# A change to a kernel

A Trainium2 kernel in raw Bass. Each change is traced through the code before it is run; then its result is given, and at the end why.

## The inputs

From the reference program:

~~~python
kernel_name = 'mk_seq_preln_d1_jaxref_r4_a006e2'
~~~

The reference program's inputs, by name, type and shape:

~~~text
L0_attn_x: float32 [2, 2048, 256]
L0_attn_wq: float32 [256, 256]
L0_attn_bq: float32 [256]
L0_attn_wk: float32 [256, 256]
L0_attn_bk: float32 [256]
L0_attn_wv: float32 [256, 256]
L0_attn_bv: float32 [256]
L0_attn_wo: float32 [256, 256]
L0_attn_bo: float32 [256]
L0_attn_w3d: float32 [3, 256]
L0_attn_b3d: float32 [3]
L0_ffn_gate_w: float32 [8, 256]
L0_ffn_gate_bias: float32 [8]
L0_ffn_w1: float32 [8, 256, 256]
L0_ffn_w3: float32 [8, 256, 256]
L0_ffn_w2: float32 [8, 256, 256]
L0_ffn_sw1: float32 [512, 256]
L0_ffn_sw3: float32 [512, 256]
L0_ffn_sw2: float32 [256, 512]
~~~

## The kernel

This version passes the check below. Parts that the changes do not touch are left out, as marked.

~~~python
import concourse.bass as bass
from concourse import mybir
from contextlib import ExitStack
P = 128
NB, S, D = 2, 2048, 256
NT = NB * S // P
TB = S // P
GT = 4
GB = TB // GT
KC = D // P
NX, TOPK = 8, 2
XW = D + NX
PW = 4 + NX
MW = XW + PW
VW = 2 * XW + 2
TRI = sum(S - P * k for k in range(TB))
KR = 32
NR = P
# ... lines 19 to 24 left out
NE = 8
NG = NT // GT
NS = 512
MC = NS // P
NSLOT = NT * TOPK + NX - 1
N_CHOSEN = 19
RW = D + 6
MEAN, RSTD, FIRST, HOME, W1, DW = range(D, RW)
NYS = 4
# ... lines 34 to 44 left out
def wide_tile(T, i):
    return flat(T[:, bass.ds(i, 1), 0:XW])
def flat(ap):
    return ap.rearrange("p a n -> p (a n)")
def tile_of(T, i):
    return flat(T[:, bass.ds(i, 1), 0:D])
def attention_and_experts(nc, x, wv, bv, woT, bo, w3dT, b3d, gateT, gate_bias, wT, sw13T, sw2T, out):
# ... lines 52 to 57 left out
    outer = ExitStack()
    X = outer.enter_context(nc.sbuf_tensor("X", [P, NT, XW], f32))
    st1 = outer.enter_context(nc.sbuf_tensor("st1", [P, NT, 6], f32))
# ... lines 61 to 72 stand in the diff
        wmv = sb("wmv", [P, KC, 2])
        M_hi = sb("M_hi", [P, KC, MW], f32r)
# ... lines 75 to 78 left out
        shift = sb("shift", [P, XW])
# ... lines 80 to 87 left out
        mv = sb("mv", [P, TB, 2])
        std = sb("std", [P, TB])
        rstd = sb("rstd", [P, TB])
        VO = sb("VO", [P, TB, VW], f32r)
# ... lines 92 to 97 left out
        terms = sb("terms", [P, TB, 9])
        t3 = sb("t3", [P, TB, 3])
# ... lines 100 to 112 stand in the diff
                return first.enter_context(nc.sbuf_tensor(name, shape, f32))
            wv_raw = early("wv_raw", [P, KC, D])
            woT_raw = early("woT_raw", [P, KC, D])
# ... lines 116 to 122 left out
        bank = [ctx.enter_context(nc.psum_tensor(f"a_bank{i}", [P, 512], f32)) for i in range(8)]
# ... lines 124 to 126 left out
        w3_ps, reach_ps = bank[3][:, 0:PW], bank[3][:, PW:PW + 3]
        wo_ps, wog_ps = bank[6], bank[7][:, 0:KC * NX]
        P_ps = bank[4][:, 0:GT * PW].rearrange("p (t c) -> p t c", t=GT)
# ... lines 130 to 135 stand in the diff
        s_wo = sem("s_wo")
        s_w3 = sem("s_w3")
# ... lines 138 to 143 left out
        s_wor = sem("s_wor")
        s_wog = sem("s_wog")
# ... lines 146 to 151 stand in the diff
        s_Mps = sem("s_Mps")
        s_const = sem("s_const")
# ... lines 154 to 161 left out
        s_std = sem("s_std")
        s_rstd = sem("s_rstd")
        s_T = sem("s_T")
        s_xth = sem("s_xth")
        s_xtl = sem("s_xtl")
        s_vps = [sem(f"s_vps{i}") for i in range(2)]
        s_pps = sem("s_pps")
        s_voh = sem("s_voh")
# ... lines 170 to 183 left out
        s_q = sem("s_q")
# ... lines 185 to 191 left out
        s_eb = sem("s_eb")
        s_acc = sem("s_acc")
        s_rd = sem("s_rd")
        s_x1 = sem("s_x1")
# ... lines 196 to 203 left out
        blocks = [(Q, kt) for Q in range(GB) for kt in range(GT * Q + GT)]
        NBLK = len(blocks)
# ... lines 206 to 225 left out
        def _(sp):
# ... lines 227 to 233 left out
            for i in range(0, NSLOT, 9):
                w = min(9, NSLOT - i)
                sp.dma_start(xs_p[:, i:i + w, :], blank[:, :].unsqueeze(1).to_broadcast([P, w, RW]))\
                  .then_inc(s_zero, 16)
            sp.wait_ge(s_zero, 128)
# ... lines 239 to 244 stand in the diff
            pool.memset(part[:, :], 0.0).then_inc(s_const, 1)
            pool.memset(eps_col[:, :], EPS).then_inc(s_const, 1)
            pool.memset(mean_of[:, :], 1.0 / D).then_inc(s_const, 1)
            pool.memset(w3_raw[:, :, 3:4], 0.0).then_inc(s_const, 1)
            pool.memset(one_zero[:, :, 0], 1.0).then_inc(s_const, 1)
            pool.memset(one_zero[:, :, 1], 0.0).then_inc(s_const, 1)
            pool.memset(blank[:, :], 0.0).then_inc(s_const, 1)
            pool.iota(no_row[:, :], pattern=[[P, NSLOT]], base=TOPK * NT * P, channel_multiplier=1,
                      allow_small_or_imprecise_dtypes=True).then_inc(s_const, 1)
            pool.wait_ge(s_const, 9)
            pool.memset(blank[:, FIRST:FIRST + 1], -1.0).then_inc(s_const, 1)
            pool.affine_select(out=ident[:, :], in_=ident[:, :], compare_op=ALU.not_equal, fill=1.0, base=0,
                               pattern=[[-1, P]], channel_multiplier=1).then_inc(s_const, 1)
            for b in range(NB):
# ... lines 259 to 264 left out
                if b == 0:
# ... lines 266 to 270 left out
                    for k in range(2):
                        pool.tensor_copy(bv_all[:, k, :, :], bv_col[:, k, :].unsqueeze(2).to_broadcast([P, KC, P]))\
# ... lines 273 to 279 stand in the diff
                    pool.wait_ge(s_e2, b * NBLK + sq_blocks.index((kt // GT, kt)) + 1 + NQ)
                    pool.affine_select(out=blk, in_=blk, compare_op=ALU.is_ge, fill=1.0e30, base=0,
                                       pattern=[[1, P]], channel_multiplier=-1).then_inc(s_diag, 1)
                    pool.wait_ge(s_diag, 2 * (b * TB + kt) + 1)
                    pool.affine_select(out=blk, in_=blk, compare_op=ALU.not_equal, fill=0.0, base=0,
                                       pattern=[[1, P]], channel_multiplier=-1).then_inc(s_diag, 1)
# ... lines 286 to 291 left out
                if b == 0:
                    pool.wait_ge(s_c, 1)
                    pool.wait_ge(s_bo, 16)
                    pool.tensor_tensor(shift[:, 0:D], shift[:, 0:D], bo_all[:, :], ALU.add).then_inc(s_shift, 1)
                    pool.wait_ge(s_shift, 1)
# ... lines 297 to 306 stand in the diff
                if b == 0:
                    pool.wait_ge(s_f, N_POS)
                group_shift(2)
                if b > 0:
                    group_shift(3)
                for kt in range(half):
# ... lines 313 to 324 stand in the diff
            act.dma_start(woT_raw[:, :, :], woT.rearrange("(c p) n -> p c n", c=KC)).then_inc(s_wo, 16)
            act.dma_start(w3_raw[:, :, 0:3], w3dT.rearrange("(c p) n -> p c n", c=KC)).then_inc(s_w3, 16)
# ... lines 327 to 333 left out
            for b in range(NB):
# ... lines 335 to 338 left out
                def group_hi(g):
                    for c in range(KC):
                        act.wait_ge(s_T, KC * (b * GB + g) + c + 1)
                        act.activation(XT_hi[:, g % 2, c, :], T_ps[g % 2][c][:, :], ACT.Copy).then_inc(s_xth, 1)
# ... lines 343 to 409 left out
                for half in halves:
# ... lines 411 to 419 left out
                    for Q in half:
                        for kt in range(GT * Q + GT):
                            blk = block_of(Q, kt)[0]
                            act.activation(blk, blk, ACT.Exp, scale=-SCALE).then_inc(s_exp, 1)
                            if n - AHEAD >= N_HI_POOL:
                                high_part(n - AHEAD)
# ... lines 426 to 432 stand in the diff
            dve.sem_inc(s_vol, GT)
            dve.sem_inc(s_e2, NQ)
            dve.sem_inc(s_x1, 2 * GT)
# ... lines 436 to 443 left out
            def first_statistics(g):
# ... lines 445 to 448 left out
                for t in range(g * GT, g * GT + GT):
                    dve.wait_ge(s_st, t + 1)
                    dve.bn_aggr(mv[:, t, :], st[:, t, :]).then_inc(s_mv, 1)
            def over_std(b, g0, n):
                tiles = slice(g0 * GT, (g0 + n) * GT)
                dve.wait_ge(s_std, b * GB + g0 + n)
# ... lines 455 to 461 stand in the diff
                    dve.tensor_tensor(XT_lo[:, g % 2, c, :], T_ps[g % 2][c][:, :],
                                      XT_hi[:, g % 2, c, :].bitcast(f32), ALU.subtract).then_inc(s_xtl, 1)
            dve.wait_ge(s_const, 11)
            dve.tensor_copy(VO[:, :, XW:XW + 2], one_zero[:, :, :]).then_inc(s_M, 1)
# ... lines 466 to 510 left out
            for b in range(NB):
# ... lines 512 to 608 left out
                def finish(Q, j):
# ... lines 610 to 619 left out
                    dve.wait_ge(s_xc, t + 1)
                    dve.scalar_tensor_tensor(out=wide_tile(X, t), in0=O_ps[Q % 2][j][:, 0:XW], scalar=rden[:, j:j + 1],
# ... lines 622 to 627 stand in the diff
                    if b + 1 < NB and 0 <= n - N_STAT <= TB:
                        statistics(b + 1, n - N_STAT)
                    if Q > 0 and kt < GT - 1:
# ... lines 631 to 640 stand in the diff
        @block.tensor
        def _(pe):
            pe.sem_inc(s_eb, NE)
            pe.wait_ge(s_const, 11)
            def group_transpose(b, g):
                G = b * GB + g
                pe.wait_ge(s_x[g], 16 * b + 16)
                for c in range(KC):
                    pe.wait_ge(s_xtl, KC * G + c + 1)
                    for j in range(GT):
                        mm = pe.transpose(T_ps[g % 2][c][:, j * P:(j + 1) * P],
                                          X[:, G * GT + j, c * P:(c + 1) * P], ident[:, :])
                    mm.then_inc(s_T, 1)
            def positions(b):
                g = GB - 1
                G = b * GB + g
# ... lines 657 to 665 left out
            def values(b, g, tiles):
                G = b * GB + g
# ... lines 668 to 722 left out
            for b in range(NB):
# ... lines 724 to 763 left out
                first = len(halves[0])
                need = {(0, 0): 2, (1, 0): 3, (1, GT): 4, (2, 0): 6, (2, 2 * GT): 7, (3, 3 * GT): 8}
                for n, (Q, kt) in enumerate(sq_blocks):
# ... lines 767 to 774 left out
                    pe.matmul(Q_ps[n % NQ][:, 0:w], KTl[0:NR, key], QT[0:NR, q0:q0 + w], start=False, stop=True)\
                      .then_inc(s_q, 1)
                    if Q == first - 1 and N_FIRST + kt < len(TURNS):
                        turn(N_FIRST + kt)
                for n, (Q, kt) in enumerate(blocks):
# ... lines 780 to 785 stand in the diff
                    q0 = max(kt, GT * Q)
                    for qt in range(q0, GT * Q + GT):
                        j = qt - GT * Q
                        if kt == 0:
                            pe.wait_ge(s_x1, b * TB + GT * Q + j + 1)
# ... lines 791 to 795 left out
                        mm = pe.matmul(O_ps[Q % 2][j][:, 0:XW + 2], E_lo[:, n % NE, cols], VO[:, kt, 0:XW + 2],
                                       start=False, stop=(kt == qt))
                        if kt == qt and j < GT - 1:
                            mm.then_inc(s_acc, 1)
                    mm.then_inc(s_eb, 1)
    with ExitStack() as ctx:
        def sb(name, shape, dt=f32):
# ... lines 803 to 811 stand in the diff
        pick = [sb(f"pick{k}", [P, NT, NX]) for k in range(TOPK)]
        tmp = sb("tmp", [P, NT, NX])
        chosen = sb("chosen", [P, NT, NX], bf16)
        red = sb("red", [P, NT])
        red2 = sb("red2", [P, NT])
        biased = sb("biased", [P, NT, NX])
# ... lines 818 to 824 stand in the diff
        home = sb("home", [P, NSLOT])
# ... lines 826 to 851 stand in the diff
            with nc.sbuf_tensor("W_lo", [P, KC, NX, 3 * D], f32r) as W_lo:
# ... lines 853 to 889 stand in the diff
        s_T = sem("f_T")
        s_xth = sem("f_xth")
        s_xtl = sem("f_xtl")
        s_g = sem("f_g")
        s_u = sem("f_u")
        s_sg = sem("f_sg")
        s_hf = sem("f_hf")
        s_hh = sem("f_hh")
        s_hl = sem("f_hl")
        s_hu = sem("f_hu")
        s_z = sem("f_z")
        s_zf = sem("f_zf")
        s_r = sem("f_r")
        s_ex = sem("f_ex")
        s_cnt = sem("f_cnt")
        s_slot = sem("f_slot")
# ... lines 906 to 909 left out
        s_wr = sem("f_wr")
        s_wrh = sem("f_wrh")
# ... lines 912 to 924 left out
        s_yst = [sem(f"f_yst{i}") for i in range(NYS)]
        s_yg = [sem(f"f_yg{g}") for g in range(NG)]
        s_meta = sem("f_meta")
        s_mt = sem("f_mt")
        s_y = sem("f_y")
# ... lines 930 to 935 stand in the diff
        def group_to_add(n):
            return {2: [0], 3: [1], 4: [2], 5: [3, 4], 6: [5], 7: [6]}.get(n - MC * HALF, [])
        def pairs_to_add(n):
            return {1: [0], 2: [1], 3: [2], 4: [3, 4], 5: [5], 6: [6], 7: [7]}.get(n - MC * HALF, [])
        def rows_back(v):
            return 16 * len(range(v, NSLOT, NYS))
        block = ctx.enter_context(nc.Block())
        @block.sync
# ... lines 944 to 951 stand in the diff
            sp.wait_ge(s_T, KC * HALF)
            for g in range(NG):
                sp.wait_ge(s_sc[g], 16 * TOPK * GT)
            for k in range(4):
                sp.dma_start(XS[:, k, :], xs_p[:, k, :]).then_inc(s_xs[k], 16)
# ... lines 957 to 962 left out
            for g in range(NG):
                for k in range(TOPK):
                    sp.dma_start(YG[:, g * GT:(g + 1) * GT, k, :],
                                 ys_p[:, k * NT + g * GT:k * NT + (g + 1) * GT, :]).then_inc(s_yg[g], 16)
            for g in range(NG):
                for t in range(g * GT, g * GT + GT):
                    sp.wait_ge(s_y, t + 1)
                    sp.dma_start(out_v[:, t, :], X[:, t, 0:D]).then_inc(s_out, 16)
# ... lines 971 to 1000 stand in the diff
                                        in_=X[:, t, 0:RW], in_offset=None).then_inc(s_sc[t // GT], 16)
            pool.wait_ge(s_home, 1)
            pool.wait_ge(s_slot, 1)
# ... lines 1004 to 1027 left out
            for i in range(NSLOT):
# ... lines 1029 to 1032 left out
                pool.indirect_dma_start(out=ys, out_offset=bass.IndirectOffsetOnAxis(ap=to_row[:, i:i + 1], axis=0),
                                        in_=YS[:, i % NYS, :], in_offset=None).then_inc(s_yst[i % NYS], 16)
# ... lines 1035 to 1041 stand in the diff
                    act.wait_ge(s_T, KC * G + c + 1)
                    act.activation(XT_hi[:, place(G), c, :], T_ps[c][:, :], ACT.Copy).then_inc(s_xth, 1)
# ... lines 1044 to 1048 left out
            def chunk_hi(n):
                act.wait_ge(s_hf, n + 1)
                if n >= 2:
                    act.wait_ge(s_hu, n - 1)
                act.activation(h_hi[:, n % 2, :], hf[:, n % 2, :], ACT.Copy).then_inc(s_hh, 1)
            def shared(groups):
                for G in groups:
# ... lines 1056 to 1075 stand in the diff
                act.activation(hT_hi[:, v, :, :], HT_ps[v][:, 0:D].rearrange("p (c n) -> p c n", c=KC), ACT.Copy)\
                   .then_inc(s_hTh, 1)
            def silu(i, v):
                act.wait_ge(s_s1, i + 1)
                act.activation(sr[:, v, :], S_ps[v][:, 0:D], ACT.Silu).then_inc(s_sr, 1)
# ... lines 1081 to 1100 left out
            group_hi(HALF)
            for v in range(NYS):
                act.wait_ge(s_yst[v], rows_back(v))
# ... lines 1104 to 1110 stand in the diff
            def normalised(out, t):
                return dve.tensor_scalar(out, tile_of(X, t), flat(mv[:, bass.ds(t, 1), 0:1]), rstd[:, bass.ds(t, 1)],
                                         ALU.subtract, ALU.mult)
            def group_xn(G):
                for j in range(GT):
                    normalised(XN[:, place(G), j, :], G * GT + j).then_inc(s_xn, 1)
            def group_lo(G):
                for c in range(KC):
# ... lines 1119 to 1124 stand in the diff
                ins.then_inc(s_r, 1)
                dve.wait_ge(s_r, step[0])
            def over_e(ap):
                return ap[:, :].unsqueeze(2).to_broadcast([P, NT, NX])
# ... lines 1129 to 1170 stand in the diff
            done(dve.tensor_scalar(n_i[:, :], upto[:, :, NT - 1], float(P - 1), None, ALU.add))
            done(dve.tensor_scalar(n_j[:, :], n_i[:, :], P.bit_length() - 1, None, ALU.logical_shift_right))
# ... lines 1173 to 1175 left out
            done(dve.tensor_tensor(base[:, :], ends[:, :], n_f[:, :], ALU.subtract))
            done(dve.tensor_scalar(base[:, :], base[:, :], float(P), None, ALU.mult))
# ... lines 1178 to 1184 stand in the diff
                done(dve.tensor_reduce(red[:, :], tmp[:, :, :], AX.X, ALU.add))
                dve.tensor_copy(slot[k][:, :], red[:, :]).then_inc(s_slot, 1)
# ... lines 1187 to 1205 left out
            def add_shared(G, z):
                if z == 0:
                    dve.wait_ge(s_z, G + 1)
                else:
                    dve.wait_ge(s_hu, MC * G + MC)
                dve.wait_ge(s_sc[G], 16 * TOPK * GT)
                xz = X[:, G * GT + 2 * z:G * GT + 2 * z + 2, 0:D]
                dve.tensor_tensor(xz, xz, Z_ps[z][:, :].rearrange("p (t n) -> p t n", t=2), ALU.add).then_inc(s_zf, 1)
# ... lines 1214 to 1225 stand in the diff
                            for g in group_to_add(n):
# ... lines 1227 to 1246 stand in the diff
            shared(range(HALF))
            def hidden_lo(i, v):
# ... lines 1249 to 1288 left out
        def _(pe):
# ... lines 1290 to 1293 left out
            def group_transpose(G):
                pe.wait_ge(s_xn, GT * G + GT)
                for c in range(KC):
                    pe.wait_ge(s_xtl, N_XTL + KC * (G - 1) + c + 1)
                    for j in range(GT):
                        mm = pe.transpose(T_ps[c][:, j * P:(j + 1) * P], XN[:, place(G), j, c * P:(c + 1) * P],
                                          ident[:, :])
                    mm.then_inc(s_T, 1)
# ... lines 1302 to 1312 left out
            def outputs(n):
                G, m = n // MC, n % MC
                pe.wait_ge(s_hl, n + 1)
                for j in range(GT):
# ... lines 1317 to 1319 left out
                    mm = three(Z_ps[j // 2][:, (j % 2) * D:(j % 2 + 1) * D], h_hi[:, n % 2, tok],
# ... lines 1321 to 1325 left out
            def shared(groups, ahead):
                for G in groups:
                    for n in range(MC * G, MC * G + MC):
                        if n not in ahead:
# ... lines 1330 to 1348 stand in the diff
            pe.wait_ge(s_zf, 2 * HALF)
            expert_reg = [pe.alloc_register(f"expert{q}") for q in range(4)]
# ... lines 1351 to 1355 left out
            def transpose_tokens(i, v, slot4, k4):
                pe.wait_ge(s_sn, i + 1)
                pe.wait_ge(s_xsl, i + 1)
                for c in range(KC):
                    mm = pe.transpose(XT_ps[v][:, c * P:(c + 1) * P], XSN[:, i % 2, c * P:(c + 1) * P], ident[:, :])
# ... lines 1361 to 1421 left out
~~~

## The check

Each version is built for the chip and then run in the instruction-level simulator with its race detector on. The run must end, and the outputs must be finite and agree with the reference within bounds. A version can fail by a data race, a semaphore race, a deadlock, NaN or inf, wrong values, a read of memory that it has not written, or a refusal by the build. The simulator fills memory that was never written with NaN and refuses most reads of bytes that still belong to an earlier tile. The race detector takes semaphore waits and drains, with what follows from them, as order. Queue order serves between TensorE's matmuls and transposes, except in the row-tile case below; on another engine it does not order a compute instruction's write after an earlier compute instruction's read, whatever the distance. It also counts as data races, when nothing orders them, two engines on one PSUM bank and 32-partition quadrant, reads included; two matmuls from different row tiles of one tiling mode into one bank and quadrant; and two Pool instructions in which different Q7 cores both read or both write the same 16 partitions, the cores being counted from each operand's start partition. A wait on an engine's compute instruction covers its earlier compute instructions. Most reads of SBUF or PSUM bytes last written under another tensor's name are refused, padding included.

## Change 1, to the kernel above

~~~diff
--- before.py
+++ after.py
@@ -61,12 +61,40 @@
     mv1 = outer.enter_context(nc.sbuf_tensor("mv1", [P, NT, 2], f32))
     ident = outer.enter_context(nc.sbuf_tensor("ident", [P, P], f32))
     eps_col = outer.enter_context(nc.sbuf_tensor("eps_col", [P, 1], f32))
+    std1 = outer.enter_context(nc.sbuf_tensor("std1", [P, NT], f32))
+    rstd1 = outer.enter_context(nc.sbuf_tensor("rstd1", [P, NT], f32))
     table = outer.enter_context(nc.sbuf_tensor("table", [P, 1], f32))
+    before = outer.enter_context(nc.sbuf_tensor("before", [P, P], bf16))
+    ones_b = outer.enter_context(nc.sbuf_tensor("ones_b", [P, P], bf16))
+    one8 = outer.enter_context(nc.sbuf_tensor("one8", [P, NX], f32))
+    keep = outer.enter_context(nc.sbuf_tensor("keep", [P, NX, NT], f32))
+    rank = outer.enter_context(nc.sbuf_tensor("rank", [P, NX], f32))
+    tile_id = outer.enter_context(nc.sbuf_tensor("tile_id", [P, NSLOT], f32))
+    with ExitStack() as first:
+        XT_hi = first.enter_context(nc.sbuf_tensor("XT_hi", [P, 2, KC, GT * P], f32r))
+        XT_lo = first.enter_context(nc.sbuf_tensor("XT_lo", [P, 2, KC, GT * P], f32r))
+    with ExitStack() as first:
+        QT = first.enter_context(nc.sbuf_tensor("QT", [P, S], f32r))
+        KTh = first.enter_context(nc.sbuf_tensor("KTh", [P, S], f32r))
+        KTl = first.enter_context(nc.sbuf_tensor("KTl", [P, S], f32r))
+    def whole_and_low(name, shape):
+        with nc.sbuf_tensor(name + "_raw", shape, f32) as raw:
+            pass
+        return raw, outer.enter_context(nc.sbuf_tensor(name + "_lo", shape, f32r))
+    sw13_hi = outer.enter_context(nc.sbuf_tensor("sw13_hi", [P, KC, 2 * NS], f32r))
+    sw13_raw, sw13_lo = whole_and_low("sw13", [P, KC, 2 * NS])
+    sw2_hi = outer.enter_context(nc.sbuf_tensor("sw2_hi", [P, MC, D], f32r))
+    sw2_raw, sw2_lo = whole_and_low("sw2", [P, MC, D])
+    with ExitStack() as first:
+        XN = first.enter_context(nc.sbuf_tensor("XN2", [P, 2, GT, D], f32))
+        XT2_hi = first.enter_context(nc.sbuf_tensor("XT2_hi", [P, 2, KC, GT * P], f32r))
+        XT2_lo = first.enter_context(nc.sbuf_tensor("XT2_lo", [P, 2, KC, GT * P], f32r))
     with ExitStack() as ctx:
         def sb(name, shape, dt=f32):
             return ctx.enter_context(nc.sbuf_tensor(name, shape, dt))
         def sem(name):
             return ctx.enter_context(nc.semaphore(name))
+        E = sb("E", [P, TRI])
         w3_raw = sb("w3_raw", [P, KC, PW])
         mean_of = sb("mean_of", [P, P])
         wst = sb("wst", [P, KC, 6])
@@ -100,13 +128,6 @@
         t3b = sb("t3b", [P, TB, 3])
         nrm = sb("nrm", [P, TB, 2])
         nrm2 = sb("nrm2", [P, TB, 2, 2])
-        with ExitStack() as first:
-            XT_hi = first.enter_context(nc.sbuf_tensor("XT_hi", [P, 2, KC, GT * P], f32r))
-            XT_lo = first.enter_context(nc.sbuf_tensor("XT_lo", [P, 2, KC, GT * P], f32r))
-        QT = sb("QT", [P, S], f32r)
-        KTh = sb("KTh", [P, S], f32r)
-        KTl = sb("KTl", [P, S], f32r)
-        E = sb("E", [P, TRI])
         rden = sb("rden", [P, GT])
         with ExitStack() as first:
             def early(name, shape):
@@ -130,6 +151,7 @@
         F_ps = bank[4:8]
         O_ps = (bank[4:8], bank[0:4])
         Q_ps = bank[0:4]
+        N_ps = bank[4:6]
         s_x = [sem(f"s_x_group{g}") for g in range(GB)]
         s_zero = sem("s_zero")
         s_wv = sem("s_wv")
@@ -146,6 +168,16 @@
         s_wogr = sem("s_wogr")
         s_xg = sem("s_xg")
         s_st1 = sem("s_st1")
+        s_mv1 = sem("s_mv1")
+        s_std1 = sem("s_std1")
+        s_rstd1 = sem("s_rstd1")
+        s_xn0 = sem("s_xn0")
+        s_t0 = sem("s_t0")
+        s_h0 = sem("s_h0")
+        s_lgc = sem("s_lgc")
+        s_w = [sem(f"s_w{k}") for k in range(2)]
+        s_shi = sem("s_shi")
+        s_const2 = sem("s_const2")
         s_wc = sem("s_wc")
         s_w3m = sem("s_w3m")
         s_w3c = sem("s_w3c")
@@ -239,6 +271,9 @@
             sp.dma_start(xs_p[:, :, HOME:HOME + 1], no_row[:, :].unsqueeze(2), allow_slow_non_contiguous=True)\
               .then_inc(s_zero, 16)
             sp.wait_ge(s_zero, 144)
+            sp.wait_ge(s_q, NB * NBLK)
+            sp.dma_start(sw13_raw[:, :, :], sw13T.rearrange("(c p) n -> p c n", p=P)).then_inc(s_w[0], 16)
+            sp.dma_start(sw2_raw[:, :, :], sw2T.rearrange("(c p) n -> p c n", p=P)).then_inc(s_w[1], 16)
         @block.gpsimd
         def _(pool):
             pool.memset(ident[:, :], 0.0).then_inc(s_const, 1)
@@ -273,7 +308,7 @@
                             .then_inc(s_bv, 1)
                 def add_shift(tiles):
                     for t in tiles:
-                        pool.tensor_tensor(wide_tile(X, b * TB + t), wide_tile(X, b * TB + t), shift[:, :], ALU.add)\
+                        pool.tensor_tensor(tile_of(X, b * TB + t), tile_of(X, b * TB + t), shift[:, 0:D], ALU.add)\
                             .then_inc(s_xc, 1)
                 def diagonal(kt):
                     blk = E[:, off(kt):off(kt) + P]
@@ -297,10 +332,6 @@
                 pool.wait_ge(s_st, TB * (b + 1))
                 def group_shift(g):
                     pool.wait_ge(s_T, KC * ((b * GB + g) + 1))
-                    if g < GB - 1:
-                        pool.wait_ge(s_voh, b * TB + g * GT + GT)
-                    else:
-                        pool.wait_ge(s_xg, b + 1)
                     add_shift(range(g * GT, g * GT + GT))
                 group_shift(0)
                 group_shift(1)
@@ -313,12 +344,36 @@
                     diagonal(kt)
                 if b == 0:
                     group_shift(3)
+                pool.wait_ge(s_voh, b * TB + TB - GT)
+                pool.wait_ge(s_xg, b + 1)
+                logits = X[:, b * TB:(b + 1) * TB, D:XW]
+                pool.tensor_tensor(logits, logits, shift[:, D:XW].unsqueeze(1).to_broadcast([P, TB, NX]), ALU.add)\
+                    .then_inc(s_lgc, 1)
                 for n in range(NE):
                     high_part(n)
                 for kt in range(half, TB):
                     diagonal(kt)
                 for n in range(NE, N_HI_POOL):
                     high_part(n)
+                if b == 0:
+                    pool.memset(before[:, :], 1.0).then_inc(s_const2, 1)
+                    pool.memset(ones_b[:, :], 1.0)
+                    pool.memset(one8[:, :], 1.0)
+                    pool.memset(keep[:, :, 1:NT], 1.0)
+                    pool.memset(keep[:, :, 0:1], 0.0)
+                    pool.iota(rank[:, :], pattern=[[-1, NX]], base=NX, channel_multiplier=0,
+                              allow_small_or_imprecise_dtypes=True)
+                    pool.iota(tile_id[:, :], pattern=[[1, NSLOT]], base=0, channel_multiplier=0,
+                              allow_small_or_imprecise_dtypes=True)
+                    pool.wait_ge(s_const2, 1)
+                    pool.affine_select(out=before[:, :], in_=before[:, :], compare_op=ALU.is_gt, fill=0.0, base=0,
+                                       pattern=[[1, P]], channel_multiplier=-1)
+            pool.wait_ge(s_eb, (NB - 1) * NBLK + NE + blocks.index((GB - 1, GT)))
+            for w, (raw, hi, lo) in enumerate(((sw13_raw, sw13_hi, sw13_lo), (sw2_raw, sw2_hi, sw2_lo))):
+                pool.wait_ge(s_w[w], 16)
+                pool.tensor_copy(hi[:, :, :], raw[:, :, :]).then_inc(s_shi, 1)
+                pool.wait_ge(s_shi, w + 1)
+                pool.tensor_tensor(lo[:, :, :], raw[:, :, :], hi[:, :, :].bitcast(f32), ALU.subtract)
         @block.scalar
         def _(act):
             act.dma_start(wv_raw[:, :, :], wv.rearrange("(c p) n -> p c n", c=KC)).then_inc(s_wv, 16)
@@ -426,7 +481,11 @@
                             n += 1
                 for n in range(NBLK - AHEAD, NBLK):
                     high_part(n)
-            act.activation(table[:, :], eps_col[:, :], ACT.Sqrt)
+            act.wait_ge(s_mv1, TB)
+            act.activation(std1[:, 0:TB], mv1[:, 0:TB, 1], ACT.Sqrt, bias=eps_col[:, 0:1]).then_inc(s_std1, 1)
+            for c in range(KC):
+                act.wait_ge(s_t0, c + 1)
+                act.activation(XT2_hi[:, 0, c, :], N_ps[c][:, :], ACT.Copy).then_inc(s_h0, 1)
         @block.vector
         def _(dve):
             dve.sem_inc(s_xtl, 2 * KC)
@@ -455,7 +514,7 @@
                 dve.reciprocal(rstd[:, tiles], std[:, tiles]).then_inc(s_rstd, n)
             def aggregate(t):
                 dve.wait_ge(s_st1, t + 1)
-                dve.bn_aggr(mv1[:, t, :], st1[:, t, :])
+                dve.bn_aggr(mv1[:, t, :], st1[:, t, :]).then_inc(s_mv1, 1)
             def group_lo(b, g):
                 for c in range(KC):
                     dve.wait_ge(s_xth, KC * (b * GB + g) + c + 1)
@@ -622,6 +681,7 @@
                                              in1=wide_tile(X, t), op0=ALU.mult, op1=ALU.add).then_inc(s_x1, 1)
                     dve.wait_ge(s_x1, t + 1 + 2 * GT)
                     dve.bn_stats(st1[:, t, :], tile_of(X, t)).then_inc(s_st1, 1)
+                dve.wait_ge(s_lgc, b + 1)
                 for n, (Q, kt) in enumerate(blocks):
                     if n >= N_LO:
                         split_lo(n)
@@ -631,10 +691,23 @@
                         finish(Q - 1, kt)
                         if kt == GT - 2:
                             finish(Q - 1, kt + 1)
+                if b + 1 == NB:
+                    dve.wait_ge(s_std1, 1)
+                    dve.reciprocal(rstd1[:, 0:TB], std1[:, 0:TB]).then_inc(s_rstd1, 1)
+                    dve.wait_ge(s_rstd1, 1)
+                    dve.wait_ge(s_mv1, TB)
+                    for j in range(GT):
+                        dve.tensor_scalar(XN[:, 0, j, :], tile_of(X, j), mv1[:, j, 0:1], rstd1[:, j:j + 1],
+                                          ALU.subtract, ALU.mult).then_inc(s_xn0, 1)
                 for j in range(GT):
                     finish(GB - 1, j)
                     if b + 1 < NB and j == 1:
                         group_lo(b + 1, 0)
+                    if b + 1 == NB and j == 1:
+                        for c in range(KC):
+                            dve.wait_ge(s_h0, c + 1)
+                            dve.tensor_tensor(XT2_lo[:, 0, c, :], N_ps[c][:, :], XT2_hi[:, 0, c, :].bitcast(f32),
+                                              ALU.subtract)
                 if b + 1 < NB:
                     over_std(b + 1, 0, GB)
             aggregate(NT - 1)
@@ -780,6 +853,14 @@
                     if b + 1 < NB and n == NBLK - 1:
                         pe.wait_ge(s_x1, b * TB + 2 * GT + GT * (GB - 1))
                         group_transpose(b + 1, 0)
+                    if b + 1 == NB and n == NBLK - 3:
+                        pe.wait_ge(s_x1, b * TB + 2 * GT + GT * (GB - 1))
+                        pe.wait_ge(s_xn0, GT)
+                        for c in range(KC):
+                            for j in range(GT):
+                                mm = pe.transpose(N_ps[c][:, j * P:(j + 1) * P], XN[:, 0, j, c * P:(c + 1) * P],
+                                                  ident[:, :])
+                            mm.then_inc(s_t0, 1)
                     pe.wait_ge(s_el, b * NBLK + n + 1)
                     if (Q, kt) == (1, 0):
                         pe.wait_ge(s_e2, (b + 1) * NBLK + NQ)
@@ -803,9 +884,25 @@
             return ctx.enter_context(nc.sbuf_tensor(name, shape, dt))
         def sem(name):
             return ctx.enter_context(nc.semaphore(name))
-        mv = mv1
-        std = sb("std2", [P, NT])
-        rstd = sb("rstd2", [P, NT])
+        mv, std, rstd = mv1, std1, rstd1
+        XT_hi, XT_lo = XT2_hi, XT2_lo
+        with ExitStack() as first:
+            first.enter_context(nc.sbuf_tensor("rows_turned", [P, 3, 2 * KC * GT * P], f32))
+            sg = first.enter_context(nc.sbuf_tensor("sg", [P, 2, GT * P], f32))
+            h_hi = first.enter_context(nc.sbuf_tensor("h_hi", [P, 2, GT * P], f32r))
+            with nc.sbuf_tensor("hf", [P, 2, GT * P], f32) as hf:
+                pass
+            h_lo = first.enter_context(nc.sbuf_tensor("h_lo", [P, 2, GT * P], f32r))
+        XS = sb("XS", [P, 4, RW])
+        XSN = sb("XSN", [P, 2, D])
+        YS = sb("YS", [P, NYS, D])
+        sr = sb("sr", [P, 2, D])
+        hr = sb("hr", [P, 2, D])
+        hT_hi = sb("hT_hi", [P, 2, KC, P], f32r)
+        hT_lo = sb("hT_lo", [P, 2, KC, P], f32r)
+        XST_hi = sb("XST_hi", [P, 2, KC, P], f32r)
+        XST_lo = sb("XST_lo", [P, 2, KC, P], f32r)
+        sb("rest", [P, 7 * 512 - 4 * 6])
         gbias = sb("gbias", [P, NX])
         logit = sb("logit", [P, NT, NX])
         score = sb("score", [P, NT, NX])
@@ -818,7 +915,6 @@
         slot_e = sb("slot_e", [P, NT, NX])
         total = sb("total", [P, NX, NT])
         upto = sb("upto", [P, NX, NT])
-        keep = sb("keep", [P, NX, NT])
         passed = sb("passed", [P, NSLOT, NX])
         is_first = sb("is_first", [P, NSLOT])
         back = sb("back", [P, NSLOT])
@@ -826,26 +922,13 @@
         to_row = sb("to_row", [P, NSLOT], u32)
         by_weight = sb("by_weight", [P, NSLOT])
         slot = [sb(f"slot{k}", [P, NT], u32) for k in range(TOPK)]
-        rank = sb("rank", [P, NX])
-        before = sb("before", [P, P], bf16)
-        ones_b = sb("ones_b", [P, P], bf16)
-        one8 = sb("one8", [P, NX])
         n_i = sb("n_i", [P, NX], i32)
         n_j = sb("n_j", [P, NX], i32)
         n_f = sb("n_f", [P, NX])
         ends = sb("ends", [P, NX])
         base = sb("base", [P, NX])
-        tile_id = sb("tile_id", [P, NSLOT])
         which = sb("which", [P, NSLOT])
         expert = sb("expert", [P, NSLOT], i32)
-        def whole_and_low(name, shape):
-            with nc.sbuf_tensor(name + "_raw", shape, f32) as raw:
-                pass
-            return raw, sb(name + "_lo", shape, f32r)
-        sw13_hi = sb("sw13_hi", [P, KC, 2 * NS], f32r)
-        sw13_raw, sw13_lo = whole_and_low("sw13", [P, KC, 2 * NS])
-        sw2_hi = sb("sw2_hi", [P, MC, D], f32r)
-        sw2_raw, sw2_lo = whole_and_low("sw2", [P, MC, D])
         with nc.sbuf_tensor("W_hi", [P, KC, NX, 3 * D], f32r) as W_hi:
             with nc.sbuf_tensor("W_raw", [P, KC, NX, 3 * D], f32) as W_raw:
                 pass
@@ -853,37 +936,12 @@
                 pass
         YG = sb("YG", [P, NT, TOPK, D])
         sb("W_rest", [P, 2 * KC * NX * 3 * D - NT * TOPK * D])
-        with ExitStack() as first:
-            def early(name, shape, dt=f32):
-                return first.enter_context(nc.sbuf_tensor(name, shape, dt))
-            XN = early("XN2", [P, 2, GT, D])
-            sg = early("sg", [P, 2, GT * P])
-            h_hi = early("h_hi", [P, 2, GT * P], f32r)
-            with nc.sbuf_tensor("hf", [P, 2, GT * P], f32) as hf:
-                pass
-            h_lo = early("h_lo", [P, 2, GT * P], f32r)
-            XT_hi = early("XT2_hi", [P, 2, KC, GT * P], f32r)
-            XT_lo = early("XT2_lo", [P, 2, KC, GT * P], f32r)
-        XS = sb("XS", [P, 4, RW])
-        XSN = sb("XSN", [P, 2, D])
-        YS = sb("YS", [P, NYS, D])
-        sr = sb("sr", [P, 2, D])
-        hr = sb("hr", [P, 2, D])
-        hT_hi = sb("hT_hi", [P, 2, KC, P], f32r)
-        hT_lo = sb("hT_lo", [P, 2, KC, P], f32r)
-        XST_hi = sb("XST_hi", [P, 2, KC, P], f32r)
-        XST_lo = sb("XST_lo", [P, 2, KC, P], f32r)
-        sb("rest", [P, 7 * 512 - 4 * 6 - 2 * NSLOT])
         bank = [ctx.enter_context(nc.psum_tensor(f"bank{i}", [P, 512], f32)) for i in range(8)]
-        C_ps = bank[6:8]
+        C_ps = (bank[1][:, 0:NT * NX], bank[1][:, NT * NX:2 * NT * NX])
         T_ps, G_ps, U_ps, Z_ps = bank[0:2], bank[2:4], bank[4:6], bank[6:8]
         XT_ps, S_ps, HT_ps, Y_ps = bank[0:2], bank[2:4], bank[4:6], bank[6:8]
-        s_const = sem("f_const")
         s_gate = sem("f_gate")
-        s_w = [sem(f"f_w{k}") for k in range(2)]
         s_home = sem("f_home")
-        s_shi = sem("f_shi")
-        s_slo = sem("f_slo")
         s_std = sem("f_std")
         s_rstd = sem("f_rstd")
         s_xn = sem("f_xn")
@@ -930,6 +988,7 @@
         s_yy = sem("f_yy")
         s_out = sem("f_out")
         N_XTL = KC
+        N_EARLY = 3
         HALF = 6
         def place(G):
             return G % 2 if G < HALF else (G - HALF) % 2
@@ -944,8 +1003,6 @@
         def _(sp):
             sp.dma_start(gbias[:, :], gate_bias.rearrange("(a n) -> a n", a=1).to_broadcast([P, NX]))\
               .then_inc(s_gate, 16)
-            sp.dma_start(sw13_raw[:, :, :], sw13T.rearrange("(c p) n -> p c n", p=P)).then_inc(s_w[0], 16)
-            sp.dma_start(sw2_raw[:, :, :], sw2T.rearrange("(c p) n -> p c n", p=P)).then_inc(s_w[1], 16)
             for e in range(NX):
                 sp.dma_start(W_raw[:, :, e, :], wT[e, :, :].rearrange("(c p) n -> p c n", p=P))\
                   .then_inc(s_wr, 16)
@@ -971,30 +1028,9 @@
             sp.wait_ge(s_out, 16 * NT)
         @block.gpsimd
         def _(pool):
-            def const(ins):
-                ins.then_inc(s_const, 1)
-            const(pool.memset(before[:, :], 1.0))
-            const(pool.memset(ones_b[:, :], 1.0))
-            const(pool.memset(one8[:, :], 1.0))
-            const(pool.memset(keep[:, :, 1:NT], 1.0))
-            const(pool.memset(keep[:, :, 0:1], 0.0))
-            const(pool.iota(rank[:, :], pattern=[[-1, NX]], base=NX, channel_multiplier=0,
-                            allow_small_or_imprecise_dtypes=True))
-            const(pool.iota(tile_id[:, :], pattern=[[1, NSLOT]], base=0, channel_multiplier=0,
-                            allow_small_or_imprecise_dtypes=True))
-            pool.wait_ge(s_const, 7)
-            const(pool.affine_select(out=before[:, :], in_=before[:, :], compare_op=ALU.is_gt, fill=0.0, base=0,
-                                     pattern=[[1, P]], channel_multiplier=-1))
             pool.wait_ge(s_r, 1)
             pool.iota(X[:, :, HOME], pattern=[[P, NT]], base=P * NT, channel_multiplier=1,
                       allow_small_or_imprecise_dtypes=True).then_inc(s_home, 1)
-            for c in range(KC):
-                pool.wait_ge(s_shi, c + 1)
-                pool.tensor_tensor(sw13_lo[:, c, :], sw13_raw[:, c, :], sw13_hi[:, c, :].bitcast(f32), ALU.subtract)\
-                    .then_inc(s_slo, 1)
-            pool.wait_ge(s_shi, KC + 1)
-            pool.tensor_tensor(sw2_lo[:, :, :], sw2_raw[:, :, :], sw2_hi[:, :, :].bitcast(f32), ALU.subtract)\
-                .then_inc(s_slo, 1)
             def scatter(t, k):
                 pool.indirect_dma_start(out=xs,
                                         out_offset=bass.IndirectOffsetOnAxis(ap=slot[k][:, t:t + 1], axis=0),
@@ -1035,7 +1071,8 @@
         @block.scalar
         def _(act):
             act.sem_inc(s_ys, 2)
-            act.activation(std[:, :], mv[:, :, 1], ACT.Sqrt, bias=eps_col[:, 0:1]).then_inc(s_std, 1)
+            act.sem_inc(s_xth, KC)
+            act.activation(std[:, TB:NT], mv[:, TB:NT, 1], ACT.Sqrt, bias=eps_col[:, 0:1]).then_inc(s_std, 1)
             act.activation(table[:, :], eps_col[:, :], ACT.Exp)
             def group_hi(G):
                 for c in range(KC):
@@ -1056,20 +1093,16 @@
                     for n in range(MC * G, MC * G + MC):
                         gate_silu(n)
                         chunk_hi(n)
-                        if n % MC == 2 and G + 1 in groups:
+                        if n % MC == (3 if G == 0 else 2) and G + 1 in groups:
                             group_hi(G + 1)
-                        if n < KC * NX:
-                            act.activation(W_hi[:, n % KC, n // KC, :], W_raw[:, n % KC, n // KC, :],
+                        w = n - MC
+                        if w == 0:
+                            act.wait_ge(s_wr, 16 * NX)
+                        if 0 <= w < KC * NX:
+                            act.activation(W_hi[:, w % KC, w // KC, :], W_raw[:, w % KC, w // KC, :],
                                            ACT.Copy).then_inc(s_wrh, 1)
             act.wait_ge(s_r, 3)
             act.activation(tmp[:, :, :], logit[:, :, :], ACT.Exp).then_inc(s_ex, 1)
-            group_hi(0)
-            act.wait_ge(s_w[0], 16)
-            for c in range(KC):
-                act.activation(sw13_hi[:, c, :], sw13_raw[:, c, :], ACT.Copy).then_inc(s_shi, 1)
-            act.wait_ge(s_w[1], 16)
-            act.activation(flat(sw2_hi), flat(sw2_raw), ACT.Copy).then_inc(s_shi, 1)
-            act.wait_ge(s_wr, 16 * NX)
             shared(range(HALF))
             def hidden_hi(i, v):
                 act.wait_ge(s_hT, i + 1)
@@ -1104,7 +1137,8 @@
             shared(range(HALF, NG))
         @block.vector
         def _(dve):
-            dve.sem_inc(s_xtl, KC)
+            dve.sem_inc(s_xtl, 2 * KC)
+            dve.sem_inc(s_xn, GT)
             dve.sem_inc(s_xsl, 2)
             dve.sem_inc(s_hTl, 2)
             dve.sem_inc(s_hr, 2)
@@ -1119,6 +1153,16 @@
                     dve.wait_ge(s_xth, KC * G + c + 1)
                     dve.tensor_tensor(XT_lo[:, place(G), c, :], T_ps[c][:, :], XT_hi[:, place(G), c, :].bitcast(f32),
                                       ALU.subtract).then_inc(s_xtl, 1)
+            def hidden_whole(n):
+                dve.wait_ge(s_sg, n + 1)
+                dve.wait_ge(s_u, n + 1)
+                if n >= 2:
+                    dve.wait_ge(s_hu, n - 1)
+                dve.tensor_tensor(hf[:, n % 2, :], U_ps[n % 2][:, :], sg[:, n % 2, :], ALU.mult).then_inc(s_hf, 1)
+            def hidden_low(n):
+                dve.wait_ge(s_hh, n + 1)
+                dve.tensor_tensor(h_lo[:, n % 2, :], hf[:, n % 2, :], h_hi[:, n % 2, :].bitcast(f32),
+                                  ALU.subtract).then_inc(s_hl, 1)
             step = [0]
             def done(ins):
                 step[0] += 1
@@ -1129,42 +1173,47 @@
             def over_t(ap):
                 return ap[:, :].unsqueeze(1).to_broadcast([P, NT, NX])
             dve.wait_ge(s_std, 1)
-            dve.reciprocal(rstd[:, :], std[:, :]).then_inc(s_rstd, 1)
+            dve.reciprocal(rstd[:, TB:NT], std[:, TB:NT]).then_inc(s_rstd, 1)
             dve.wait_ge(s_rstd, 1)
             done(dve.tensor_tensor(logit[:, :, :], X[:, :, D:XW], over_e(rstd), ALU.mult))
             done(dve.tensor_reduce(red[:, :], logit[:, :, :], AX.X, ALU.max))
             done(dve.tensor_tensor(logit[:, :, :], logit[:, :, :], over_e(red), ALU.subtract))
-            group_xn(0)
             dve.tensor_copy(X[:, :, MEAN], mv[:, :, 0]).then_inc(s_cols, 1)
             dve.tensor_copy(X[:, :, RSTD], rstd[:, :]).then_inc(s_cols, 1)
             dve.wait_ge(s_gate, 16)
-            dve.wait_ge(s_const, 8)
             dve.wait_ge(s_ex, 1)
             done(dve.tensor_reduce(red[:, :], tmp[:, :, :], AX.X, ALU.add))
             done(dve.reciprocal(red2[:, :], red[:, :]))
             done(dve.tensor_tensor(score[:, :, :], tmp[:, :, :], over_e(red2), ALU.mult))
             done(dve.tensor_tensor(biased[:, :, :], score[:, :, :], over_t(gbias), ALU.add))
-            group_lo(0)
             for k in range(TOPK):
                 done(dve.tensor_reduce(red[:, :], biased[:, :, :], AX.X, ALU.max))
                 done(dve.tensor_tensor(tmp[:, :, :], biased[:, :, :], over_e(red), ALU.is_equal))
+                if k == 0:
+                    hidden_whole(0)
                 done(dve.tensor_tensor(tmp[:, :, :], tmp[:, :, :], over_t(rank), ALU.mult))
+                if k == 1:
+                    hidden_low(1)
                 done(dve.tensor_reduce(red2[:, :], tmp[:, :, :], AX.X, ALU.max))
                 done(dve.tensor_tensor(pick[k][:, :, :], over_t(rank), over_e(red2), ALU.is_equal))
                 if k + 1 < TOPK:
+                    hidden_low(0)
                     dve.tensor_scalar(X[:, :, FIRST], red2[:, :], -1.0, float(NX), ALU.mult, ALU.add).then_inc(s_cols, 1)
                     dve.wait_ge(s_cols, 3)
                     done(dve.scalar_tensor_tensor(out=biased[:, :, :], in0=pick[k][:, :, :], scalar=-3.0e38,
                                                   in1=biased[:, :, :], op0=ALU.mult, op1=ALU.add))
+                    hidden_whole(1)
             done(dve.tensor_tensor(chosen[:, :, :], pick[0][:, :, :], pick[1][:, :, :], ALU.add))
             assert step[0] == N_CHOSEN
+            hidden_whole(2)
             for k, out in ((1, X[:, :, W1]), (0, X[:, :, DW])):
                 done(dve.tensor_tensor(tmp[:, :, :], pick[k][:, :, :], score[:, :, :], ALU.mult))
                 done(dve.tensor_reduce(out, tmp[:, :, :], AX.X, ALU.add))
             done(dve.tensor_tensor(X[:, :, DW], X[:, :, DW], X[:, :, W1], ALU.subtract))
+            hidden_low(2)
             dve.wait_ge(s_cols, 3)
             dve.wait_ge(s_cnt, 1)
-            done(dve.tensor_copy(total[:, :, :], C_ps[1][:, 0:NT * NX].rearrange("p (t e) -> p e t", t=NT)))
+            done(dve.tensor_copy(total[:, :, :], C_ps[1].rearrange("p (t e) -> p e t", t=NT)))
             flat3 = [ap[:, :, :].rearrange("p e t -> p (e t)") for ap in (keep, total, upto)]
             done(dve.tensor_tensor_scan(out=flat3[2], data0=flat3[0], data1=flat3[1], initial=0.0,
                                         op0=ALU.mult, op1=ALU.add))
@@ -1178,7 +1227,7 @@
             done(dve.tensor_tensor(upto[:, :, :], upto[:, :, :], total[:, :, :], ALU.subtract))
             done(dve.tensor_tensor(upto[:, :, :], upto[:, :, :],
                                    base[:, :].unsqueeze(2).to_broadcast([P, NX, NT]), ALU.add))
-            done(dve.tensor_tensor(slot_e[:, :, :], C_ps[0][:, 0:NT * NX].rearrange("p (t e) -> p t e", t=NT),
+            done(dve.tensor_tensor(slot_e[:, :, :], C_ps[0].rearrange("p (t e) -> p t e", t=NT),
                                    upto[:, :, :].rearrange("p e t -> p t e"), ALU.add))
             for k in range(TOPK):
                 done(dve.tensor_tensor(tmp[:, :, :], pick[k][:, :, :], slot_e[:, :, :], ALU.mult))
@@ -1214,12 +1263,8 @@
             def shared(groups):
                 for G in groups:
                     for n in range(MC * G, MC * G + MC):
-                        dve.wait_ge(s_sg, n + 1)
-                        dve.wait_ge(s_u, n + 1)
-                        if n >= 2:
-                            dve.wait_ge(s_hu, n - 1)
-                        dve.tensor_tensor(hf[:, n % 2, :], U_ps[n % 2][:, :], sg[:, n % 2, :],
-                                          ALU.mult).then_inc(s_hf, 1)
+                        if n >= N_EARLY:
+                            hidden_whole(n)
                         if n == MC:
                             slot_experts()
                         if G >= HALF:
@@ -1227,20 +1272,20 @@
                                 add_routed(g)
                             for g in pairs_to_add(n):
                                 add_pairs(g)
-                        dve.wait_ge(s_hh, n + 1)
-                        dve.tensor_tensor(h_lo[:, n % 2, :], hf[:, n % 2, :],
-                                          h_hi[:, n % 2, :].bitcast(f32), ALU.subtract).then_inc(s_hl, 1)
-                        if n < KC * NX:
-                            dve.wait_ge(s_wrh, n + 1)
-                            dve.tensor_tensor(W_lo[:, n % KC, n // KC, :], W_raw[:, n % KC, n // KC, :],
-                                              W_hi[:, n % KC, n // KC, :].bitcast(f32), ALU.subtract)\
+                        if n >= N_EARLY:
+                            hidden_low(n)
+                        w = n - MC
+                        if 0 <= w < KC * NX:
+                            dve.wait_ge(s_wrh, w + 1)
+                            dve.tensor_tensor(W_lo[:, w % KC, w // KC, :], W_raw[:, w % KC, w // KC, :],
+                                              W_hi[:, w % KC, w // KC, :].bitcast(f32), ALU.subtract)\
                                .then_inc(s_wrl, 1)
                         if n % MC == 0 and G - 1 in groups:
                             add_shared(G - 1, 0)
                             add_shared(G - 1, 1)
                         if n % MC == 1 and G + 1 in groups:
                             group_xn(G + 1)
-                        if n % MC == 2 and G + 1 in groups:
+                        if n % MC == (3 if G == 0 else 2) and G + 1 in groups:
                             group_lo(G + 1)
                 add_shared(groups[-1], 0)
                 add_shared(groups[-1], 1)
@@ -1330,19 +1375,21 @@
                             products(n)
                         if n > MC * groups[0]:
                             outputs(n - 1)
-                        if n % MC == 2 and G + 1 in groups:
+                        if n == 2:
+                            counts()
+                        if n % MC == (3 if G == 0 else 2) and G + 1 in groups:
+                            if G == 0:
+                                pe.wait_ge(s_slot, 1)
                             group_transpose(G + 1)
                 outputs(MC * groups[-1] + MC - 1)
-            group_transpose(0)
-            pe.wait_ge(s_slo, 2)
+            def counts():
+                pe.wait_ge(s_r, N_CHOSEN)
+                rhs = chosen[:, :, :].rearrange("p t e -> p (t e)")
+                pe.matmul(C_ps[0], before[:, :], rhs, start=True, stop=True)
+                pe.matmul(C_ps[1], ones_b[:, :], rhs, start=True, stop=True).then_inc(s_cnt, 1)
+            pe.sem_inc(s_T, KC)
             products(0)
             products(1)
-            pe.wait_ge(s_slo, 3)
-            pe.wait_ge(s_const, 8)
-            pe.wait_ge(s_r, N_CHOSEN)
-            rhs = chosen[:, :, :].rearrange("p t e -> p (t e)")
-            pe.matmul(C_ps[0][:, 0:NT * NX], before[:, :], rhs, start=True, stop=True)
-            pe.matmul(C_ps[1][:, 0:NT * NX], ones_b[:, :], rhs, start=True, stop=True).then_inc(s_cnt, 1)
             shared(range(HALF), (0, 1))
             pe.wait_ge(s_slot, 3)
             pe.wait_ge(s_wrl, KC * NX)
~~~

### Trace

1. Hunks in order.
- Outer stack: gains std1, rstd1, routing constants, QT/KTh/KTl, sw13/sw2 weights and the XN/XT2 addresses. E becomes the first tensor of the inner stack.
- PSUM and semaphores: N_ps = bank[4:6], plus s_mv1, s_std1, s_rstd1, s_xn0, s_t0, s_h0, s_lgc, s_w, s_shi, s_const2.
- SP loads shared weights in block one. Pool splits the logits shift off, builds constants, and splits the weights.
- ACT, DVE and PE prepare group 0 of phase two in block one.
- Phase two: the area holding XN, XT, sg, h and, over them, XS, YS, sr, hT, XST is reordered. C_ps moves into bank[1].
- Phase-two streams: initial increments replace group 0; three hidden chunks interleave with routing; W splitting shifts by MC.

2. Weights over QT, KTh, KTl. QT is 2048*4 = 8192 bytes, and the three are 24576. sw13_hi 8192, sw13 raw/lo 8192, sw2_hi 4096 and sw2 raw/lo 4096 also make 24576. Does a load land on live keys? SP waits `s_q, NB * NBLK` = 80, the last Q matmul of both batches, and earlier users of these bytes feed those matmuls. Pool reads raw after `s_w[w]` 16 and hi after `s_shi` w+1. The lo write takes raw's own addresses elementwise. No conflict.

3. XN, XT2_hi, XT2_lo over E. They cover E columns 0-2047, 2048-4095 and 4096-6143. DVE writes XN after `wait_ge(s_std1, 1)` (ACT's Exp and high parts done) and `wait_ge(s_rstd1, 1)`, a wait on its own instruction, covering its split_lo reads. Pool's high parts precede the DVE lo parts that use them. ACT writes XT2_hi after s_t0, which follows s_xn0. Ordered.

4. Can the cycle PE n = 37 → s_xn0 → DVE → s_std1 → ACT close? NBLK = 40. ACT's and DVE's last slots need block 39-8 = 31, which PE has finished before n = 37. Finishes of Q = 2 run by n = 26. No cycle appears; where aggregate runs inside finish is left out. N_ps banks 4 and 5 held Q = 2's output; PE waits s_x1 ≥ 16+8+12 = 36, that is 28 finishes, while Q = 3 uses banks 0-3. DVE reads N_ps after ACT's s_h0. No bank conflict.

5. Logits shift. Pool waits s_voh ≥ 16b+12 and s_xg ≥ b+1, the same conditions as the removed per-group waits. DVE waits `s_lgc, b + 1` before any finish reads wide_tile. Pool's earlier diagonals need, besides Pool's own s_diag, only s_e2. This holds.

6. Phase-two counts. s_T starts at 2, s_xth 2, s_xtl 4, s_xn 4. group_transpose(1) waits s_xn 8 and s_xtl 3 and 4. PE order is products 0, 1; outputs(0); products(2), outputs(1), counts(); products(3), outputs(2), group_transpose(1). DVE's hidden_low(0) and hidden_low(1) precede `chosen`; hidden_whole(2) needs s_u 3, issued before counts(). step counts 3+4+10+1+1 = 19 = N_CHOSEN. DVE then waits s_cnt. No deadlock.

7. C_ps in bank[1], also T_ps[1]. The second start clears bits, not data, as the Trainium skill's PSUM page states. group_transpose(1) waits `s_slot, 1`, after both DVE reads. Safe. W splitting: w = 0..15 at n = 4..19, inside 24 chunks.

8. The reordered area, in bytes from its base. Old order: XN 0-8191, sg 8192-12287, h_hi -16383, hf/h_lo -20479, XT_hi 20480-28671, XT_lo -36863. New order: XN 0-8191, XT_hi 8192-16383, XT_lo 16384-24575, sg 24576-28671, h_hi, h_lo. The second set has unchanged offsets: XS is 4*262*4 = 4192, XSN 4192-6239, YS 6240-10335, sr 10336-12383, hr -14431, hT_hi -16479, hT_lo -18527, XST_hi -20575, XST_lo -22623. The total is 36864 both ways.

9. First switch, shared groups to experts. SP loads XS over XN only, after `s_T, KC * HALF` = 12 (2 initial plus 5 groups of 2). PE waits `s_zf, 2 * HALF` before expert work, so XT and h readers are finished before sr, hT, XST and YS are written. Ordered.

10. Second switch, experts to groups 6 and 7. ACT's lines are `group_hi(HALF)`, then `for v in range(NYS): act.wait_ge(s_yst[v], rows_back(v))`. place(6) = 0, so group_hi(6) writes XT_hi[:, 0], bytes 8192-12287. YS slots are 1024 bytes: v=1 7264-8287, v=2 8288-9311, v=3 9312-10335. The c = 0 write, 8192-10239, hits the end of slot 1, all of slot 2 and nearly all of slot 3. Are their DMAs finished?

11. The readers are `in_=YS[:, i % NYS, :]` indirect DMAs on Pool with `.then_inc(s_yst[i % NYS], 16)`. Rows 67, 69, 70 use slots 3, 1, 2 last. Reusing a slot can only cover the DMA four rows earlier; the last ones are covered only by the rows_back wait, which ACT issues after group_hi(6). In the old layout XT_hi place 0 was 20480-24575, off YS, and the wait stood before sg, which was over YS. The wait was not moved with the layout.

12. Could another path order it? group_hi(6) waits s_T, from PE's group_transpose(6), which waits s_xn and s_xtl from DVE. group_xn(6) writes XN 0-4095, over XS, so that write needs no YS wait. DVE's tail and PE's tail are left out, so an s_yst wait there cannot be excluded; the printed lines show none. The ordering a kernel author has for a DMA is its completion semaphore, per the Trainium skill's DMA page.

13. XT_lo place 0 (16384-20479) now also lies over the end of hT_hi, hT_lo and XST_hi; its order against PE's last expert matmuls depends on left-out lines.

14. Weighing. Block one, the routing interleave and the bank change close. The tail overwrite of YS by XT_hi before the s_yst waits is unclosed by any printed line and would be reported as a race between ACT's write and the scatter DMA's read; wrong rows would be secondary. The forecast is a data race, with residual doubt from the hidden tail lines.

Verdict before the run: it fails with a data race (chance of passing: 23 in 100).

### Result

The version read memory that it had not written, or went out of bounds.

~~~text
RuntimeError: Attempt to read data for sbuf tensor YS (id: 85) accessed memory that's potentially conflicting with
  - XT2_hi (line 90, 
~~~

## Trying a fix

Steps 10 and 11 found this. The refused read of YS, id 85, is the scatter's read of bytes that ACT's group_hi(6) had written as XT2_hi, "line 90"; the message is cut after it. The rows_back waits must precede that write.

~~~diff
--- before.py
+++ after.py
@@ -1132,7 +1132,7 @@
                 if i >= 0:
                     output(i, i % 2)
-            group_hi(HALF)
             for v in range(NYS):
                 act.wait_ge(s_yst[v], rows_back(v))
+            group_hi(HALF)
             shared(range(HALF, NG))
         @block.vector
~~~

Every scatter has completed before ACT writes XT2_hi over YS. XT2_lo follows s_xth, so it likely also follows the last expert matmuls, which feed YS. No count or size changes. The new risk is a deadlock, if a left-out line makes the last YS rows depend on s_xth of group 6. The initial act.sem_inc(s_ys, 2) suggests that ACT writes those rows earlier in its own queue, so this is unlikely. A hidden second race remains possible. Chance of passing: 83 in 100.

The patched version passed the check.

The pass confirms that the early write of group 6 was the fault, and bears out that the moved waits cause no deadlock, which the try had argued without seeing the left-out lines. The patched version was not run on a chip. The patch cures the fault and keeps the new layout. It gives up the overlap of `group_hi(HALF)` with the last scatters, and no other printed place needs mending.

## Why change 1 failed

The check's own rule decides: most reads of bytes last written under another tensor's name are refused. Which row's scatter met it is not printed; one of the last rows, up to 70, is likely.

A chip could be harmed: by the DMA page only the full completion count shows that the data has landed, so wrong rows could be scattered (not run).

The trace in hindsight. Steps 10 to 12 found the cause with the right bytes; step 14 gave it the wrong class. It said the overlap "would be reported as a race between ACT's write and the scatter DMA's read". That assumed the missing wait would be reported first as a race.

The two accesses carry different tensor names, so once ACT's write lands before a pending scatter's read, the check refuses that read. The overlap worked out in step 10 pointed to this refusal before the run, though whether the write would land first depended on timing.

The open question of step 13 was no failure in the patched version, which keeps these overlaps and passed the check.

To carry over. When a change reorders tensors that share an area across phases, recompute every overlap in bytes and check that each wait for the old user's last accesses, its DMAs included, still stands before the new user's first write to those bytes. If that write can land before a pending read under another name, this checker may refuse the read, as it did here.
